# A change to a kernel

A Trainium2 kernel in raw Bass for eight cores. Each change is traced through the code before it is run; then its result is given, and at the end why.

## The inputs

From the reference program:

~~~python
kernel_name = 'mk_sandwich_d1_jaxref_1024_826f98'
def setup_inputs(seed: int = 0):
    np.random.seed(seed)
    _w = jnp.asarray
    def _L0_attn_setup():
        import math
        import jax, jax.numpy as jnp
        import numpy as np
        N_HEAD = 16
        STEP_DIM = 4
        def _make_mask(T):
            m = jnp.tril(jnp.ones((T, T), dtype=jnp.float32))
            cols = jnp.arange(T)
            keep_col = cols % STEP_DIM != STEP_DIM - 1
            return m * keep_col[None, :].astype(jnp.float32)
        key = jax.random.key(seed)
        ks = jax.random.split(key, 9)
        B, T, C = (2, 2048, 1024)
        s = 1.0 / math.sqrt(C)
        return {'x': jax.random.normal(ks[0], (B, T, C), dtype=jnp.float32), 'Wq': jax.random.normal(ks[1], (C, C), dtype=jnp.float32) * s, 'bq': jnp.zeros((C,), dtype=jnp.float32), 'Wk': jax.random.normal(ks[2], (C, C), dtype=jnp.float32) * s, 'bk': jnp.zeros((C,), dtype=jnp.float32), 'Wv': jax.random.normal(ks[3], (C, C), dtype=jnp.float32) * s, 'bv': jnp.zeros((C,), dtype=jnp.float32), 'Wp': jax.random.normal(ks[4], (C, C), dtype=jnp.float32) * s, 'bp': jnp.zeros((C,), dtype=jnp.float32)}
    _L0_attn_in = _L0_attn_setup()
    def _L0_ffn_setup():
        import jax, jax.numpy as jnp
        import numpy as np
        NUM_OPS, B, T, D = (8, 8, 512, 1024)
        key = jax.random.key(seed)
        k1, k2, k3, k4 = jax.random.split(key, 4)
        x = jax.random.normal(k1, (B, T, D), dtype=jnp.float32)
        W = jax.random.normal(k2, (NUM_OPS, D, D), dtype=jnp.float32) * 0.02
        b = jnp.zeros((NUM_OPS, D), dtype=jnp.float32)
        logits = 0.001 * jax.random.normal(k3, (NUM_OPS,), dtype=jnp.float32)
        u = jax.random.uniform(k4, (NUM_OPS,), dtype=jnp.float32, minval=1e-06, maxval=1.0 - 1e-06)
        return {'x': x, 'W': W, 'b': b, 'logits': logits, 'u': u}
    _L0_ffn_in = _L0_ffn_setup()
    _d = {
        "L0_attn_x": _L0_attn_in["x"],
        "L0_attn_Wq": _L0_attn_in["Wq"],
        "L0_attn_bq": _L0_attn_in["bq"],
        "L0_attn_Wk": _L0_attn_in["Wk"],
        "L0_attn_bk": _L0_attn_in["bk"],
        "L0_attn_Wv": _L0_attn_in["Wv"],
        "L0_attn_bv": _L0_attn_in["bv"],
        "L0_attn_Wp": _L0_attn_in["Wp"],
        "L0_attn_bp": _L0_attn_in["bp"],
        "L0_ffn_W": _L0_ffn_in["W"],
        "L0_ffn_b": _L0_ffn_in["b"],
        "L0_ffn_logits": _L0_ffn_in["logits"],
        "L0_ffn_u": _L0_ffn_in["u"],
    }
    _x0 = _d["L0_attn_x"]
    _d["L0_attn_x"] = jax.random.normal(jax.random.fold_in(jax.random.key(seed), 1), (4, 4096, 1024), dtype=_x0.dtype)
    del _x0
    return _d
~~~

## The kernel

This version passes the check below. Parts that the changes do not touch are left out, as marked.

~~~python
import numpy as np
import ml_dtypes
import concourse.bass as bass
import concourse.mybir as mybir
from concourse.bass_utils import run_bass_kernel_spmd
from concourse.bass_core_rust import IndirectOffsetOnAxis
F32 = mybir.dt.float32
BF16 = mybir.dt.bfloat16
I32 = mybir.dt.int32
AF = mybir.ActivationFunctionType
ALU = mybir.AluOpType
AX = mybir.AxisListType
B, T, C, H, D = 4, 4096, 1024, 16, 64
KT = 3072
TQ = 2048
NT = 4
EPS = 1e-5
SBUF_LOW = 2176
SBUF_HIGH = 229368
LOG8 = float(np.log(8.0))
BAND = 86
N0 = [0, 84, 170, 256, 340, 426]
DIAG = [[0], [1], [2, 5], [3, 4]]
def host_masks(r):
    m = np.zeros((128, 6, BAND), dtype=np.float32)
    for j in range(6):
        key = 128 * j + np.arange(128)
        pos = 4 * (key // 3) + key % 3
        query = 2 * (N0[j] + np.arange(BAND)) + r
        m[:, j, :] = pos[:, None] <= query[None, :]
    return np.ascontiguousarray(m.reshape(128, 6 * BAND))
def steps_of(t):
    full = [[(c, 0, 512, 0)] for c in range(6 * t)]
    diag = []
    for js in DIAG:
        off, parts = 0, []
        for j in js:
            parts.append((6 * t + j, N0[j], 512 - N0[j], off))
            off += 512 - N0[j]
        diag.append(parts)
    return full + diag
STEPS = []
FIRST, LAST = [], []
for _t in range(NT):
    for _hp in range(8):
        FIRST.append(len(STEPS) // 2)
        STEPS += [(8 * _t + _hp, parts) for parts in steps_of(_t)]
        LAST.append(len(STEPS) // 2 - 1)
NP = len(STEPS) // 2
BASE = [FIRST[8 * t] for t in range(NT)]
COUNT = [LAST[8 * t + 7] + 1 - FIRST[8 * t] for t in range(NT)]
def masked(s):
    k, parts = STEPS[s]
    return parts[0][0] >= 6 * (k // 8)
def unit_us(u):
    return {"K": 1.32, "Q": 1.73, "V": 1.73, "N": 0.4, "C": 0.2, "O": 1.73, "F": 1.73}[u[0]]
def proj_units(n):
    q = [("Q", n, e) for e in range(8)]
    k0, k1 = [[("K", g, e) for e in range(8)] for g in (2 * n, 2 * n + 1)]
    v0, v1 = [[("V", g, sc, eh) for sc in range(3) for eh in range(2)] for g in (2 * n, 2 * n + 1)]
    k0 = k0[:3] + [("N", "Q", n, 0)] + k0[3:6] + [("N", "Q", n, 1)] + k0[6:]
    v0 = v0[:3] + [("N", "K", 2 * n, 0)] + v0[3:5] + [("N", "K", 2 * n, 1)] + v0[5:]
    v1 = v1[:2] + [("N", "K", 2 * n + 1, 0)] + v1[2:4] + [("N", "K", 2 * n + 1, 1)] + v1[4:] + [("C", n)]
    return q + k0 + v0 + k1 + v1
def lead_units():
    t = [("T", i) for i in range(10)]
    k0, k1 = [[("K", g, e) for e in range(8)] for g in (0, 1)]
    q = [("Q", 0, e) for e in range(8)]
    v0, v1 = [[("V", g, sc, eh) for sc in range(3) for eh in range(2)] for g in (0, 1)]
    nk, nq = [("N", "K", g, h) for g in range(2) for h in range(2)], [("N", "Q", 0, h) for h in range(2)]
    out = t[:3] + k0[:6] + t[3:4] + k0[6:] + t[4:6] + k1[:5] + nk[:1] + k1[5:] + nk[1:2]
    out += v0[:1] + t[6:7] + v0[1:2] + nk[2:3] + v0[2:3] + t[7:8] + v0[3:4] + nk[3:] + v0[4:5] + t[8:9] + v0[5:] + t[9:]
    out += q + v1[:1] + nq[:1] + v1[1:3] + nq[1:] + v1[3:5] + [("C", 0)] + v1[5:]
    return out
def post_units():
    o = [[("O", s, eh) for eh in range(2)] for s in range(16)]
    f = [[("F", s, eh) for eh in range(2)] for s in range(16)]
    mid = o[0] + o[1]
    for s in range(2, 12):
        mid += o[s] + f[s - 2]
    mid += f[10] + f[11]
    end = o[12] + o[13] + o[14] + f[12] + o[15] + f[13] + f[14] + f[15]
    return mid, end
def spread(units, first, count):
    total = sum(unit_us(u) for u in units)
    out, done = {}, 0.0
    for u in units:
        n = 8 if u[0] in "KQVOF" else 1
        for c in range(n):
            here = out.setdefault(first + int(count * done / total), [])
            if here and here[-1][0] == u:
                here[-1] = (u, here[-1][1], c + 1)
            else:
                here.append((u, c, c + 1))
            done += unit_us(u) / n
    return out
def whole(u):
    return (u, 0, 8 if u[0] in "KQVOF" else 1)
def step_us(s):
    return sum(w for _, _, w, _ in STEPS[s][1]) / 512
def clock(fills):
    begin, end, now = [], {}, 0.0
    for m in range(NP):
        begin.append(now)
        wide = step_us(2 * m) + step_us(2 * m + 1)
        pe = 0.2 + 0.22 * wide
        for u, c0, c1 in fills.get(m, []):
            pe += unit_us(u) * (c1 - c0) / whole(u)[2]
            end[u] = now + pe
        pe += 0.1 + 0.44 * wide
        now += max(pe, 0.2 + 1.07 * wide)
    begin.append(now)
    return begin, end
def token_tiles():
    def kv(g):
        return [("kv", 384 * g + 128 * i, g % 2, 128 * i) for i in range(3)]
    def qt(n):
        return [("q", 512 * n + 128 * i, 2, 128 * i) for i in range(4)]
    out = kv(0) + kv(1) + qt(0)
    for n in range(1, 4):
        out += qt(n) + kv(2 * n) + kv(2 * n + 1)
    return out
TILES = token_tiles()
Q_TILE = [6, 10, 20, 30]
KV_TILE = [0, 3, 14, 17, 24, 27, 34, 37]
def make_order():
    ln = {i: [6.0, 8.7, 11.4, 24.0, 26.7, 29.4, 40.0, 42.7, 45.4, 48.1][i] for i in range(10)}
    come = {("K", 0, 0): 17.0, ("K", 0, 4): 25.0, ("V", 0, 0, 0): 44.0, ("Q", 0, 0): 57.0}
    lead, end, now = lead_units(), {}, 0.0
    for u in lead:
        if u[0] == "T":
            now = max(now, ln[u[1]] + 4.3)
        now = max(now, come.get(u, 0.0))
        now += 0.8 if u[0] == "T" else unit_us(u)
        end[u] = now
    lead_us = now + 1.0
    ln = {i: x - lead_us for i, x in ln.items()}
    end = {u: x - lead_us for u, x in end.items()}
    fills = {}
    for t in range(3):
        fills.update(spread(proj_units(t + 1), BASE[t], COUNT[t] * 0.94))
    mid, last = post_units()
    fills.update(spread(mid, BASE[3] + 1, COUNT[3] * 0.98))
    begin, fill_end = clock(fills)
    end.update(fill_end)
    end.update({u: begin[NP] + 17.0 + 2 * i for i, u in enumerate(last)})
    start = [begin[BASE[t]] for t in range(NT)] + [begin[NP]]
    ln.update({10 + i: end["Q", 0, 7] - 2.0 + 4.0 * i for i in range(4)})
    ln.update({14 + i: end["V", 1, 1, 1] + 5.0 + 4.0 * i for i in range(6)})
    for t in (0, 1):
        q_free, kv_free = end["Q", t + 1, 7], end["V", 2 * t + 2, 2, 1]
        ln.update({Q_TILE[t + 2] + i: max(q_free - 4.0, ln[Q_TILE[t + 2] - 1] + 4.0) + 4.2 * i for i in range(4)})
        ln.update({KV_TILE[2 * t + 4] + i: max(kv_free - 4.0, ln[KV_TILE[2 * t + 4] - 1] + 4.0) + 4.2 * i for i in range(3)})
        ln.update({KV_TILE[2 * t + 5] + i: start[t + 1] - 2.0 + 5.0 * i for i in range(3)})
    pe, dve, act, pool, sp = [], [], [], [], []
    for i, u in enumerate(lead):
        if u[0] == "T":
            pe.append((-200.0 + i, "turnin", u[1]))
        else:
            pe.append((-200.0 + i, "unit", whole(u)))
    for m in range(NP):
        pe.append((m, "qk", m))
        for i, u in enumerate(fills.get(m, [])):
            pe.append((m + 0.1 + 0.01 * i, "unit", u))
        pe.append((m + 1.5, "pv", m))
    for i, u in enumerate(last):
        pe.append((NP + 2.0 + i, "unit", whole(u)))
    squared = z_free = f_free = -200.0
    for u, x in end.items():
        if u[0] == "T":
            act.append((x + 0.1, "feature", u[1]))
        elif u[0] in "KQ":
            by_act = (u[1] // 2 if u[0] == "K" else u[1]) < 3
            (act if by_act else dve).append((x + 0.1, "evict", u))
        elif u[0] == "V":
            dve.append((x + 0.1, "evict", u))
        elif u[0] == "N":
            e4 = end[u[1], u[2], 4 * u[3] + 3]
            dve.append((max(e4 + 1.0, squared + 0.4), "square", u))
            squared = x
            dve.append((x + 0.1, "norm", u))
            if u[1:] in (("K", 3, 1), ("K", 5, 1), ("K", 7, 1), ("Q", 0, 1)):
                dve.append((x + 0.6, "bound", u[2] // 2))
        elif u[0] == "C":
            dve.append((x + 0.1, "cmax", u[1]))
            act.append((x + 0.6, "croot", u[1]))
            dve.append((x + 1.4, "negc", u[1]))
        elif u[0] == "O":
            late = 1.0 if x < start[4] else 0.4
            x = max(x, z_free)
            dve.append((x + 0.2, "zadd", u[1:]))
            if u[2] == 1:
                z_free = x + 1.2 + 5.6 * late
                dve.append((x + 1.2, "zstat", u[1]))
                act.append((x + 1.2 + 4.0 * late, "zroot", u[1]))
                dve.append((x + 1.2 + 5.5 * late, "x1", u[1]))
                act.append((x + 1.2 + 10.0 * late, "x1root", u[1]))
                dve.append((x + 1.2 + 11.5 * late, "ln3", u[1]))
                sp.append((x + 1.2 + 12.5 * late, "turn", u[1]))
        elif u[0] == "F":
            late = 1.0 if x < start[4] else 0.4
            x = max(x, f_free)
            dve.append((x + 0.2, "fadd", u[1:]))
            if u[2] == 1:
                f_free = x + 1.2 + 6.1 * late
                dve.append((x + 1.2, "fstat", u[1]))
                act.append((x + 1.2 + 4.0 * late, "froot", u[1]))
                dve.append((x + 1.2 + 6.0 * late, "final", u[1]))
                sp.append((x + 1.2 + 9.0 * late, "store", u[1]))
                if u[1] + 4 < 16:
                    sp.append((x + 1.2 + 12.0 * late, "resid", u[1] + 4))
    for s in range(4):
        sp.append((start[3] - 1.0 + 0.01 * s, "resid", s))
    for i in range(40):
        x = ln[i]
        dve.append((x, "stats", i))
        if i < 10:
            act.append((x + 2.0, "rstd", i))
            dve.append((x + 3.3, "apply", i))
        else:
            act.append((x + 2.4, "rstd", i))
            dve.append((x + 4.3, "apply", i))
            sp.append((x + 5.3, "feature", i))
            if i + 3 < 40:
                sp.append((x + 5.4, "token", i + 3))
    sp.append((-400.0, "consts", 0))
    for i in range(10):
        sp.append((-399.0 + i, "token", i))
    sp.append((-396.5, "consts", 1))
    for i in range(3):
        sp.append((-250.0 + i, "token", 10 + i))
    dve.append((-400.0, "fixed", 0))
    act.append((-400.0, "warm", 0))
    act.append((ln[9] + 3.0, "gumbel", 0))
    dve.append((ln[9] + 12.0, "select", 0))
    dve.append((ln[39] + 4.4, "ones", 0))
    for m in range(NP):
        for a in range(2):
# ... lines 239 to 256 left out
PE_Q, DVE_Q, ACT_Q, POOL_Q, SP_Q = make_order()
def numbers(queue, *kinds):
    out = {}
    for _, kind, key in queue:
        if kind in kinds:
            out[key] = len(out) + 1
    return out
UNITS = [part[0] for _, kind, part in PE_Q if kind == "unit" and part[1] == 0]
UNIT_N = {u: i + 1 for i, u in enumerate(UNITS)}
EVD_N = numbers(DVE_Q, "evict")
EVA_N = numbers(ACT_Q, "evict")
SQ_N = numbers(DVE_Q, "square")
SQUARES = list(SQ_N)
NORM_N = numbers(DVE_Q, "norm")
MASK_N = numbers(POOL_Q, "mask")
ZADD_N = numbers(DVE_Q, "zadd")
FADD_N = numbers(DVE_Q, "fadd")
def build_nc():
    nc = bass.Bass("TRN2", target_bir_lowering=False, dynamic_dma_scratch_size=2048)
    xq_d = nc.dram_tensor("xq", [TQ, C], F32, kind="ExternalInput").ap()
    xkv_d = nc.dram_tensor("xkv", [KT, C], F32, kind="ExternalInput").ap()
    wq_d = nc.dram_tensor("wq", [C, C], F32, kind="ExternalInput").ap()
    wk_d = nc.dram_tensor("wk", [C, C], F32, kind="ExternalInput").ap()
    wv_d = nc.dram_tensor("wv", [C, C], F32, kind="ExternalInput").ap()
    wp_d = nc.dram_tensor("wp", [C, C], F32, kind="ExternalInput").ap()
    bq_d = nc.dram_tensor("bq", [128, 8], F32, kind="ExternalInput").ap()
    bk_d = nc.dram_tensor("bk", [128, 8], F32, kind="ExternalInput").ap()
    bv_d = nc.dram_tensor("bv", [1, C], F32, kind="ExternalInput").ap()
    bp_d = nc.dram_tensor("bp", [1, C], F32, kind="ExternalInput").ap()
    wf_d = nc.dram_tensor("wf", [8 * C, C], F32, kind="ExternalInput").ap()
    bf_d = nc.dram_tensor("bf", [8, C], F32, kind="ExternalInput").ap()
    lu_d = nc.dram_tensor("lu", [1, 16], F32, kind="ExternalInput").ap()
    mk_d = nc.dram_tensor("mk", [128, 6 * BAND], F32, kind="ExternalInput").ap()
    out_d = nc.dram_tensor("out", [TQ, C], F32, kind="ExternalOutput").ap()
    zscr_d = nc.dram_tensor("zscr", [32, C], F32, kind="Internal").ap()
# ... lines 292 to 306 left out
    def sb(name, shape, dt):
        size = int(np.prod(shape[1:])) * (2 if dt == BF16 else 4)
        place[name] = top[0]
        top[0] += (size + 31) // 32 * 32
        assert top[0] <= SBUF_HIGH
        return nc.alloc_sbuf_tensor_at(name, shape, dt, offset=place[name])
    def over(name, shape, dt, home, skip=0):
        return nc.alloc_sbuf_tensor_at(name, shape, dt, offset=place[home] + skip)
    Ksb = sb("Ksb", [128, 8, 8, 384], BF16)
    Vsb = sb("Vsb", [128, 24, 1040], BF16)
    QY = sb("QY", [128, NT, 8, 512], BF16)
    wkb = sb("wkb", [128, 8, C], BF16)
    wqb = sb("wqb", [128, 8, C], BF16)
    wvb = sb("wvb", [128, 8, C], BF16)
# ... lines 321 to 356 left out
    wpb = over("wpb", [128, 8, C], BF16, "wqb")
    wfb = over("wfb", [128, 8, C], BF16, "wkb")
    bpb = over("bpb", [128, C], F32, "wvb")
    bfb = over("bfb", [128, C], F32, "wvb", 4096)
# ... lines 361 to 366 left out
    sps = [nc.alloc_psum_tensor(f"sps{i}", [128, 2, 512], F32) for i in range(2)]
    yab = nc.alloc_psum_tensor("yab", [128, 1024], F32)
    pj = [nc.alloc_psum_tensor(f"pj{i}", [128, 512], F32) for i in range(2)]
    def sem(name):
        return nc.alloc_semaphore(name=name)
    s_lead = [sem(f"s_lead{i}") for i in range(10)]
    s_tok = [sem(f"s_tok{i}") for i in range(3)]
    s_turnin = sem("s_turnin")
    s_feat = sem("s_feat")
    s_cbf = sem("s_cbf")
    s_const = sem("s_const")
    s_lu = sem("s_lu")
    s_bv = sem("s_bv")
    s_w = {(n, h): sem(f"s_{n}{h}") for n in ("wk", "wq", "wv", "wp") for h in range(2)}
    s_mk = sem("s_mk")
    s_wf = [sem(f"s_wf{c}") for c in range(8)]
    s_bf = sem("s_bf")
    s_bp = sem("s_bp")
    s_fm = [sem(f"s_fm{i}") for i in range(2)]
    s_fixed = sem("s_fixed")
    s_gum = sem("s_gum")
    s_warm = sem("s_warm")
    s_sel = sem("s_sel")
    s_bn = sem("s_bn")
    s_stat = sem("s_stat")
    s_logv = sem("s_logv")
    s_rstd = sem("s_rstd")
    s_apply = sem("s_apply")
    s_unit = sem("s_unit")
    s_evd = sem("s_evd")
    s_eva = sem("s_eva")
    s_sq = sem("s_sq")
    s_norm = sem("s_norm")
    s_bnd = sem("s_bnd")
    s_cmax = sem("s_cmax")
    s_clog = sem("s_clog")
    s_croot = sem("s_croot")
    s_negc = sem("s_negc")
    s_qk = sem("s_qk")
    s_exp = sem("s_exp")
    s_mask = sem("s_mask")
    s_pv = sem("s_pv")
    s_ycopy = sem("s_ycopy")
    s_zrow = [sem(f"s_zrow{i}") for i in range(2)]
    s_zinv = sem("s_zinv")
    s_zout = sem("s_zout")
    s_zback = sem("s_zback")
    s_ynorm = sem("s_ynorm")
    s_res = [sem(f"s_res{i}") for i in range(4)]
    s_zadd = sem("s_zadd")
    s_zbn = sem("s_zbn")
    s_zstat = sem("s_zstat")
    s_zlog = sem("s_zlog")
    s_zroot = sem("s_zroot")
    s_x1 = sem("s_x1")
    s_xbn = sem("s_xbn")
    s_xstat = sem("s_xstat")
    s_xlog = sem("s_xlog")
    s_xroot = sem("s_xroot")
    s_ln3 = sem("s_ln3")
    s_turn = [sem(f"s_turn{i}") for i in range(2)]
    s_fadd = sem("s_fadd")
    s_fbn = sem("s_fbn")
    s_fstat = sem("s_fstat")
    s_flog = sem("s_flog")
    s_froot = sem("s_froot")
    s_fin = sem("s_fin")
    s_done = sem("s_done")
    s_out = [sem(f"s_out{i}") for i in range(4)]
    def evicted(u):
        if u[0] in "KQV":
            return (s_eva, EVA_N[u]) if u in EVA_N else (s_evd, EVD_N[u])
        if u[0] == "N":
            return s_norm, NORM_N[u]
        if u[0] == "C":
            return s_cmax, u[1] + 1
        return (s_zadd, ZADD_N[u[1:]]) if u[0] == "O" else (s_fadd, FADD_N[u[1:]])
    def fm_view(i):
        _, _, slot, col = TILES[i]
        return fm[slot][:, :, col:col + 128]
    def x_of(i):
        return xs_lead[i] if i < 10 else xs_in[i % 3]
    def turn_bank(i):
        return sps[i % 2][:, (i // 2) % 2, :].bitcast(BF16).rearrange("p (c f) -> p c f", c=8)
    def tensor_engine():
        PE = nc.tensor
        def wait_tiles(first, count):
            if first < 10:
                PE.wait_ge(s_feat, first + count)
            else:
                for i in (first + count - 2, first + count - 1):
                    PE.wait_ge(s_fm[i % 2], 16 * (i // 2 - 4))
        def turnin(i):
            PE.wait_ge(s_apply, i + 1)
            if i >= 4:
                PE.wait_ge(s_feat, i - 3)
            for c in range(8):
                mm = PE.transpose(turn_bank(i)[:, c, :], tok[i % 2][:, 128 * c:128 * c + 128], cbf[:, 160:288])
            mm.then_inc(s_turnin, 1)
        def unit(part):
            u, c0, c1 = part
            n = UNIT_N[u]
            ps = pj[n % 2]
            if n > 2 and c0 == 0:
                free_sem, free_n = evicted(UNITS[n - 3])
                PE.wait_ge(free_sem, free_n)
            if u[0] == "K":
                _, g, e = u
                if e == 0 and c0 == 0:
                    wait_tiles(KV_TILE[g], 3)
                if g == 0 and e % 4 == 0:
                    PE.wait_ge(s_w["wk", e // 4], 16)
                for c in range(c0, c1):
                    mm = PE.matmul(ps[:, 0:384], wkb[:, c, 128 * e:128 * e + 128], fm[g % 2][:, c, :],
                                   start=(c == 0), stop=(c == 7))
            elif u[0] == "Q":
                _, t, e = u
                if e == 0 and c0 == 0:
                    wait_tiles(Q_TILE[t], 4)
                for c in range(c0, c1):
                    if t == 0 and e == 0 and c % 4 == 0:
                        PE.wait_ge(s_w["wq", c // 4], 16)
                    mm = PE.matmul(ps[:], wqb[:, c, 128 * e:128 * e + 128], fmQ[:, c, :],
                                   start=(c == 0), stop=(c == 7))
            elif u[0] == "V":
                _, g, sc, eh = u
                for c in range(c0, c1):
                    if (g, sc, eh) == (0, 0, 0) and c % 4 == 0:
                        PE.wait_ge(s_w["wv", c // 4], 16)
                    mm = PE.matmul(ps[:], fm[g % 2][:, c, 128 * sc:128 * sc + 128],
                                   wvb[:, c, 512 * eh:512 * eh + 512], start=(c == 0), stop=(c == 7))
            elif u[0] == "N":
                w = 384 if u[1] == "K" else 512
                PE.wait_ge(s_sq, SQ_N[u])
                for j in range(4):
                    mm = PE.matmul(ps[32 * j:32 * j + 32, 0:w], cbf[:, 0:32], ksq[:, w * j:w * j + w],
                                   start=True, stop=True, tile_position=(0, 32 * j))
            elif u[0] == "C":
                PE.wait_ge(s_bnd, 4 * (u[1] + 1))
                mm = PE.matmul(ps[:, 0:8], cbf[:, 32:160], prodm[:], start=True, stop=True)
            elif u[0] == "O":
                _, s, eh = u
                t, j = s // 4, s % 4
                if j == 0 and eh == 0 and c0 == 0:
                    PE.wait_ge(s_ynorm, 16 * (t + 1))
                for c in range(c0, c1):
                    if s == 0 and eh == 0 and c % 4 == 0:
                        PE.wait_ge(s_w["wp", c // 4], 16)
                    mm = PE.matmul(ps[:], QY[:, t, c, 128 * j:128 * j + 128],
                                   wpb[:, c, 512 * eh:512 * eh + 512], start=(c == 0), stop=(c == 7))
            else:
                _, s, eh = u
                if eh == 0 and c0 == 0:
                    PE.wait_ge(s_turn[s % 2], 16 * (s // 2 + 1))
                for c in range(c0, c1):
                    if s == 0 and eh == 0:
                        PE.wait_ge(s_wf[c], 16)
                    mm = PE.matmul(ps[:], ln3T[s % 2][:, c, :],
                                   wfb[:, c, 512 * eh:512 * eh + 512], start=(c == 0), stop=(c == 7))
            if c1 == whole(u)[2]:
                mm.then_inc(s_unit, 1)
        def qk(m):
            for s in (2 * m, 2 * m + 1):
                k, parts = STEPS[s]
                t, hp = k // 8, k % 8
                if s == 2 * FIRST[8 * t]:
                    qk_ready(t)
                if s >= 2:
                    PE.wait_ge(s_exp, s - 1)
                for c, n0, w, off in parts:
                    g, kc = c // 3, 128 * (c % 3)
                    PE.matmul(sps[s % 2][:, 0, off:off + w], Ksb[0:64, g, hp, kc:kc + 128],
                              QY[0:64, t, hp, n0:n0 + w], start=True, stop=True, tile_position=(0, 0))
                    mm = PE.matmul(sps[s % 2][:, 1, off:off + w], Ksb[64:128, g, hp, kc:kc + 128],
                                   QY[64:128, t, hp, n0:n0 + w], start=True, stop=True, tile_position=(64, 0))
                mm.then_inc(s_qk, 1)
        def qk_ready(t):
            for u in (("K", 2 * t, 7), ("K", 2 * t + 1, 7), ("Q", t, 7)):
                ev_sem, ev_n = evicted(u)
                PE.wait_ge(ev_sem, ev_n)
        def pv(m):
            k, _ = STEPS[2 * m]
            t, hp = k // 8, k % 8
            if m == FIRST[k]:
                if hp == 0:
                    PE.wait_ge(s_evd, EVD_N["V", 2 * t + 1, 2, 1])
                if t == 3 and hp == 0:
                    PE.wait_ge(s_fixed, 4)
                if k > 0:
                    PE.wait_ge(s_ycopy, k)
            for s in (2 * m, 2 * m + 1):
                if masked(s):
                    PE.wait_ge(s_mask, MASK_N[s])
                else:
                    PE.wait_ge(s_exp, s + 1)
                _, parts = STEPS[s]
                for c, n0, w, off in parts:
                    first = s == 2 * FIRST[k]
                    final = s == 2 * LAST[k] + 1 and off + w == 428
                    for hd in range(2):
                        h = 2 * hp + hd
                        mm = PE.matmul(yab[0:65, 512 * hd + n0:512 * hd + n0 + w],
                                       Vsb[:, c, 65 * h:65 * h + 65], Pr[:, s % 4, hd, off:off + w],
                                       start=first, stop=final)
            mm.then_inc(s_pv, 1)
        PE.wait_ge(s_cbf, 16)
        for _, kind, key in PE_Q:
            if kind == "unit":
                unit(key)
            elif kind == "turnin":
                turnin(key)
            elif kind == "qk":
                qk(key)
            else:
                pv(key)
    def vector_engine():
        V = nc.vector
        def stats(i):
            x, st = x_of(i), lnst[:, i % 2, :]
            if i < 10:
                V.wait_ge(s_lead[i], 16)
            else:
                V.wait_ge(s_tok[i % 3], 16 * ((i - 10) // 3 + 1))
            V.bn_stats(out=st[:, 0:6], in_=x[:, 0:512]).then_inc(s_bn, 1)
            V.bn_stats(out=st[:, 6:12], in_=x[:, 512:1024]).then_inc(s_bn, 1)
            V.wait_ge(s_bn, 2 * i + 2)
            V.bn_aggr(out=st[:, 12:14], in_=st[:, 0:12]).then_inc(s_stat, 1)
        def apply(i):
            st = lnst[:, i % 2, :]
            V.wait_ge(s_rstd, i + 1)
            if i >= 12:
                V.wait_ge(s_fm[i % 2], 16 * (i // 2 - 5))
            elif i >= 2:
                V.wait_ge(s_turnin, i - 1)
            V.tensor_scalar(out=tok[i % 2][:], in0=x_of(i)[:], scalar1=st[:, 12:13], scalar2=st[:, 15:16],
                            op0=ALU.subtract, op1=ALU.mult).then_inc(s_apply, 1)
        def evict(u):
            ps = pj[UNIT_N[u] % 2]
            V.wait_ge(s_unit, UNIT_N[u])
            if u[0] == "V":
                _, g, sc, eh = u
                if u == ("V", 0, 0, 0):
                    V.wait_ge(s_bv, 16)
                dst = Vsb[:, 3 * g + sc, :].rearrange("p (h c) -> p h c", c=65)[:, 8 * eh:8 * eh + 8, 0:64]
                V.tensor_tensor(out=dst, in0=ps[:].rearrange("p (h c) -> p h c", c=64),
                                in1=bvb[:, 512 * eh:512 * eh + 512].rearrange("p (h c) -> p h c", c=64),
                                op=ALU.add).then_inc(s_evd, 1)
# ... lines 614 to 621 left out
        def square(u):
            _, what, n, half = u
            ev_sem, ev_n = evicted((what, n, 4 * half + 3))
            V.wait_ge(ev_sem, ev_n)
            if SQ_N[u] > 1:
                V.wait_ge(s_unit, UNIT_N[SQUARES[SQ_N[u] - 2]])
            if what == "K":
                src = Ksb[:, n, 4 * half:4 * half + 4, :].rearrange("p e f -> p (e f)")
                V.tensor_tensor(out=ksq[:, 0:1536], in0=src, in1=src, op=ALU.mult).then_inc(s_sq, 1)
            else:
                src = QY[:, n, 4 * half:4 * half + 4, :].rearrange("p e f -> p (e f)")
                V.tensor_tensor(out=ksq[:], in0=src, in1=src, op=ALU.mult).then_inc(s_sq, 1)
        def norm(u):
            _, what, n, half = u
            ps = pj[UNIT_N[u] % 2]
            V.wait_ge(s_unit, UNIT_N[u])
            if what == "K":
                V.reduce_max(out=nkm[:, half, n:n + 1], in_=ps[:, 0:384], axis=AX.X).then_inc(s_norm, 1)
            else:
                V.reduce_max(out=nqm[:, half:half + 1], in_=ps[:], axis=AX.X).then_inc(s_norm, 1)
        def bound(n):
            V.wait_ge(s_norm, max(NORM_N["N", "K", 2 * n + 1, 1], NORM_N["N", "Q", n, 1]))
            V.reduce_max(out=dgt[:, 0:2], in_=nkm[:, :, 0:2 * n + 2], axis=AX.X).then_inc(s_bnd, 1)
            V.wait_ge(s_bnd, 4 * n + 1)
            V.tensor_tensor(out=dgt[:, 2:4], in0=dgt[:, 0:2], in1=nqm[:], op=ALU.mult).then_inc(s_bnd, 1)
            V.wait_ge(s_bnd, 4 * n + 2)
            for h in range(2):
                V.tensor_scalar(out=prodm[:, 4 * h:4 * h + 4], in0=cfs[:, 16 + 4 * h:20 + 4 * h],
                                scalar1=dgt[:, 2 + h:3 + h], scalar2=None, op0=ALU.mult).then_inc(s_bnd, 1)
        def cmax(n):
            V.wait_ge(s_unit, UNIT_N["C", n])
            V.tensor_scalar(out=cc[:], in0=pj[UNIT_N["C", n] % 2][:, 0:8], scalar1=1e-12, scalar2=None,
                            op0=ALU.max).then_inc(s_cmax, 1)
        def negate(n):
            V.wait_ge(s_croot, n + 1)
            V.tensor_scalar(out=negc[:, 8 * n:8 * n + 8], in0=cc[:], scalar1=0.5, scalar2=-1.0,
                            op0=ALU.add, op1=ALU.mult).then_inc(s_negc, 1)
# ... lines 659 to 678 left out
        def ycopy(k):
            V.wait_ge(s_pv, LAST[k] + 1)
            if k >= 2:
                V.wait_ge(s_ynorm, 2 * k - 2)
            V.tensor_copy(out=yev[k % 2][:], in_=yab[0:65, :]).then_inc(s_ycopy, 1)
        def zinv(k):
            V.wait_ge(s_zrow[k % 2], 16 * (k // 2 + 1))
            V.reciprocal(out=zi[:, k % 2, :], in_=zr[:, k % 2, :]).then_inc(s_zinv, 1)
        def ynorm(k):
            t, hp = k // 8, k % 8
            V.wait_ge(s_zback, 16 * (k + 1))
            V.tensor_tensor(out=QY[0:64, t, hp, :], in0=yev[k % 2][0:64, 0:512], in1=zb[:, 0:512],
                            op=ALU.mult).then_inc(s_ynorm, 1)
            V.tensor_tensor(out=QY[64:128, t, hp, :], in0=yev[k % 2][0:64, 512:1024], in1=zb[:, 512:1024],
                            op=ALU.mult).then_inc(s_ynorm, 1)
        def zadd(key):
            s, eh = key
            u = ("O", s, eh)
            if u == ("O", 0, 0):
                V.wait_ge(s_bp, 16)
            V.wait_ge(s_unit, UNIT_N[u])
            if s > 0:
                V.wait_ge(s_x1, 2 * s - 1)
                V.wait_ge(s_zbn, 2 * s - 1 + eh)
            V.tensor_tensor(out=zf[:, 512 * eh:512 * eh + 512], in0=pj[UNIT_N[u] % 2][:],
                            in1=bpb[:, 512 * eh:512 * eh + 512], op=ALU.add).then_inc(s_zadd, 1)
        def zstat(s):
            st = zst[:, s % 2, :]
            for eh in range(2):
                V.wait_ge(s_zadd, ZADD_N[s, eh])
                V.bn_stats(out=st[:, 6 * eh:6 * eh + 6], in_=zf[:, 512 * eh:512 * eh + 512]).then_inc(s_zbn, 1)
            V.wait_ge(s_zbn, 2 * s + 2)
            V.bn_aggr(out=st[:, 12:14], in_=st[:, 0:12]).then_inc(s_zstat, 1)
        def x1(s):
            st, xt = zst[:, s % 2, :], xst[:, s % 2, :]
            V.wait_ge(s_zroot, s + 1)
            V.wait_ge(s_res[s % 4], 16 * (s // 4 + 1))
            V.scalar_tensor_tensor(out=xr[s % 4][:], in0=zf[:], scalar=st[:, 15:16], in1=xr[s % 4][:],
                                   op0=ALU.mult, op1=ALU.add).then_inc(s_x1, 1)
            V.tensor_tensor(out=sml[:, s % 4, 0:1], in0=st[:, 12:13], in1=st[:, 15:16], op=ALU.mult).then_inc(s_x1, 1)
            V.wait_ge(s_x1, 2 * s + 1)
            for eh in range(2):
                V.bn_stats(out=xt[:, 6 * eh:6 * eh + 6], in_=xr[s % 4][:, 512 * eh:512 * eh + 512]).then_inc(s_xbn, 1)
            V.wait_ge(s_xbn, 2 * s + 2)
            V.bn_aggr(out=xt[:, 12:14], in_=xt[:, 0:12]).then_inc(s_xstat, 1)
        def layer3(s):
            xt = xst[:, s % 2, :]
            V.wait_ge(s_xroot, s + 1)
            if s > 0:
                V.wait_ge(s_turn[(s - 1) % 2], 16 * ((s - 1) // 2 + 1))
            V.tensor_scalar(out=ln3[:], in0=xr[s % 4][:], scalar1=xt[:, 12:13], scalar2=xt[:, 15:16],
                            op0=ALU.subtract, op1=ALU.mult).then_inc(s_ln3, 1)
        def fadd(key):
            s, eh = key
            u = ("F", s, eh)
            if u == ("F", 0, 0):
                V.wait_ge(s_bf, 16)
            V.wait_ge(s_unit, UNIT_N[u])
            if s > 0:
                V.wait_ge(s_fin, 2 * s - 1)
            V.tensor_tensor(out=ff[:, 512 * eh:512 * eh + 512], in0=pj[UNIT_N[u] % 2][:],
                            in1=bfb[:, 512 * eh:512 * eh + 512], op=ALU.add).then_inc(s_fadd, 1)
        def fstat(s):
            st = fst[:, s % 2, :]
            for eh in range(2):
                V.wait_ge(s_fadd, FADD_N[s, eh])
                V.bn_stats(out=st[:, 6 * eh:6 * eh + 6], in_=ff[:, 512 * eh:512 * eh + 512]).then_inc(s_fbn, 1)
            V.wait_ge(s_fbn, 2 * s + 2)
            V.bn_aggr(out=st[:, 12:14], in_=st[:, 0:12]).then_inc(s_fstat, 1)
        def final(s):
            st, x = fst[:, s % 2, :], xr[s % 4]
            V.wait_ge(s_froot, s + 1)
            V.scalar_tensor_tensor(out=x[:], in0=ff[:], scalar=st[:, 15:16], in1=x[:],
                                   op0=ALU.mult, op1=ALU.add).then_inc(s_fin, 1)
            V.scalar_tensor_tensor(out=sml[:, s % 4, 1:2], in0=st[:, 12:13], scalar=st[:, 15:16],
                                   in1=sml[:, s % 4, 0:1], op0=ALU.mult, op1=ALU.add).then_inc(s_fin, 1)
            V.wait_ge(s_fin, 2 * s + 2)
            V.tensor_scalar(out=x[:], in0=x[:], scalar1=sml[:, s % 4, 1:2], scalar2=None,
                            op0=ALU.subtract).then_inc(s_done, 1)
# ... lines 758 to 790 left out
            elif kind == "ynorm":
                ynorm(key)
            elif kind == "zadd":
                zadd(key)
            elif kind == "zstat":
                zstat(key)
            elif kind == "x1":
                x1(key)
            elif kind == "ln3":
                layer3(key)
            elif kind == "fadd":
                fadd(key)
            elif kind == "fstat":
                fstat(key)
            else:
                final(key)
    def scalar_engine():
        A = nc.scalar
        def rstd(i):
            st = lnst[:, i % 2, :]
            A.wait_ge(s_stat, i + 1)
            A.activation(out=st[:, 14:15], in_=st[:, 13:14], func=AF.Ln, bias=cst[:, 0:1],
                         scale=1.0).then_inc(s_logv, 1)
            A.wait_ge(s_logv, i + 1)
            A.activation(out=st[:, 15:16], in_=st[:, 14:15], func=AF.Exp, scale=-0.5).then_inc(s_rstd, 1)
        def feature(i):
            A.wait_ge(s_turnin, i + 1)
            A.activation(out=fm_view(i), in_=turn_bank(i), func=AF.Copy).then_inc(s_feat, 1)
        def zroot(s):
            st = zst[:, s % 2, :]
            A.wait_ge(s_zstat, s + 1)
            A.activation(out=st[:, 14:15], in_=st[:, 13:14], func=AF.Ln, bias=cst[:, 0:1],
                         scale=1.0).then_inc(s_zlog, 1)
            A.wait_ge(s_zlog, s + 1)
            A.activation(out=st[:, 15:16], in_=st[:, 14:15], func=AF.Exp, scale=-0.5).then_inc(s_zroot, 1)
        def x1root(s):
            st = xst[:, s % 2, :]
            A.wait_ge(s_xstat, s + 1)
            A.activation(out=st[:, 14:15], in_=st[:, 13:14], func=AF.Ln, bias=cst[:, 0:1],
                         scale=1.0).then_inc(s_xlog, 1)
            A.wait_ge(s_xlog, s + 1)
            A.activation(out=st[:, 15:16], in_=st[:, 14:15], func=AF.Exp, scale=-0.5).then_inc(s_xroot, 1)
        def froot(s):
            st = fst[:, s % 2, :]
            A.wait_ge(s_fstat, s + 1)
            A.activation(out=st[:, 14:15], in_=st[:, 13:14], func=AF.Ln, bias=cst[:, 0:1],
                         scale=1.0).then_inc(s_flog, 1)
            A.wait_ge(s_flog, s + 1)
            A.activation(out=st[:, 15:16], in_=st[:, 14:15], func=AF.Exp, scale=-0.5).then_inc(s_froot, 1)
        def evict(u):
            ps = pj[UNIT_N[u] % 2]
            if u == ("K", 0, 0):
                A.wait_ge(s_const, 48)
            A.wait_ge(s_unit, UNIT_N[u])
            if u[0] == "K":
                _, g, e = u
                A.activation(out=Ksb[:, g, e, :], in_=ps[:, 0:384], func=AF.Identity,
                             bias=bkc[:, e:e + 1], scale=1.0).then_inc(s_eva, 1)
            else:
                _, t, e = u
                A.activation(out=QY[:, t, e, :], in_=ps[:], func=AF.Identity,
                             bias=bqc[:, e:e + 1], scale=1.0).then_inc(s_eva, 1)
        def croot(n):
            A.wait_ge(s_cmax, n + 1)
            A.activation(out=cc[:], in_=cc[:], func=AF.Ln).then_inc(s_clog, 1)
            A.wait_ge(s_clog, n + 1)
            A.activation(out=cc[:], in_=cc[:], func=AF.Exp, scale=0.5, bias=cst[:, 1:2]).then_inc(s_croot, 1)
        def exp(s):
            k, parts = STEPS[s]
            wide = sum(w for _, _, w, _ in parts)
            if s == 2 * FIRST[k] and k % 8 == 0:
                A.wait_ge(s_negc, k // 8 + 1)
            A.wait_ge(s_qk, s + 1)
            if s >= 4:
                A.wait_ge(s_pv, s // 2 - 1)
            A.activation(out=Pr[:, s % 4, :, 0:wide], in_=sps[s % 2][:, :, 0:wide], func=AF.Exp,
                         bias=negc[:, k:k + 1], scale=0.125).then_inc(s_exp, 1)
        for _, kind, key in ACT_Q:
            if kind == "warm":
                A.wait_ge(s_fixed, 2)
                A.activation(out=gt[:, 0:1], in_=cst[:, 0:1], func=AF.Ln).then_inc(s_warm, 1)
            elif kind == "feature":
                feature(key)
            elif kind == "gumbel":
                A.wait_ge(s_lu, 16)
                A.wait_ge(s_warm, 1)
                A.activation(out=gt[:, 0:8], in_=lub[:, 8:16], func=AF.Ln).then_inc(s_gum, 1)
                A.wait_ge(s_gum, 1)
                A.activation(out=gt[:, 8:16], in_=gt[:, 0:8], func=AF.Ln, scale=-1.0).then_inc(s_gum, 1)
            elif kind == "rstd":
                rstd(key)
            elif kind == "evict":
                evict(key)
            elif kind == "croot":
                croot(key)
            elif kind == "exp":
                exp(key)
            elif kind == "zroot":
                zroot(key)
            elif kind == "x1root":
                x1root(key)
            else:
                froot(key)
    def pool_engine():
        G = nc.gpsimd
        def load(name, dst, src, h):
            G.dma_start(out=dst[:, :, 512 * h:512 * h + 512],
                        in_=src[:, 512 * h:512 * h + 512].rearrange("(c p) f -> p c f", p=128)
                        ).then_inc(s_w[name, h], 16)
        def mask(s):
            k, parts = STEPS[s]
            G.wait_ge(s_exp, s + 1)
            for i, (c, _, _, off) in enumerate(parts):
                j = c - 6 * (k // 8)
                view = Pr[:, s % 4, :, off:off + BAND]
                op = G.tensor_tensor(out=view, in0=view, in1=mk[:, j:j + 1, :].broadcast_to([128, 2, BAND]),
                                     op=ALU.mult)
            op.then_inc(s_mask, 1)
        def load_rows(name, dst, src, h):
            G.dma_start(out=dst[:, 4 * h:4 * h + 4, :],
                        in_=src[512 * h:512 * h + 512, :].rearrange("(c p) f -> p c f", p=128)
                        ).then_inc(s_w[name, h], 16)
        for _, kind, key in POOL_Q:
            if kind == "weights":
                load("wk", wkb, wk_d, 0)
                load("wk", wkb, wk_d, 1)
                G.wait_ge(s_w["wk", 1], 16)
                load_rows("wv", wvb, wv_d, 0)
                load_rows("wv", wvb, wv_d, 1)
                G.wait_ge(s_w["wv", 1], 16)
                load_rows("wq", wqb, wq_d, 0)
                load_rows("wq", wqb, wq_d, 1)
                G.dma_start(out=mk[:].rearrange("p j f -> p (j f)"), in_=mk_d).then_inc(s_mk, 16)
                G.wait_ge(s_mk, 16)
            elif kind == "mask":
                mask(key)
            elif kind == "wp":
                G.wait_ge(s_unit, UNIT_N["Q", 3, 7])
                load_rows("wp", wpb, wp_d, 0)
                load_rows("wp", wpb, wp_d, 1)
            elif kind == "wf":
                G.wait_ge(s_sel, 8)
                G.wait_ge(s_unit, UNIT_N["K", 7, 7])
                for c in range(8):
                    G.indirect_dma_start(out=wfb[:, c, :], out_offset=None, in_=wf_d,
                                         in_offset=IndirectOffsetOnAxis(gcol[:, c:c + 1], 0)
                                         ).then_inc(s_wf[c], 16)
            else:
                G.wait_ge(s_unit, UNIT_N["V", 7, 2, 1])
                G.indirect_dma_start(out=bfb[:], out_offset=None, in_=bf_d,
                                     in_offset=IndirectOffsetOnAxis(gidx[:, 0:1], 0)).then_inc(s_bf, 16)
    def sync_engine():
        S = nc.sync
        def token(i):
            what, row, _, _ = TILES[i]
            src = xkv_d if what == "kv" else xq_d
            if i < 10:
                if i == 3:
                    S.wait_ge(s_w["wk", 0], 16)
                if i == 6:
                    S.wait_ge(s_w["wv", 0], 16)
                S.dma_start(out=x_of(i)[:], in_=src[row:row + 128, :]).then_inc(s_lead[i], 16)
            else:
                if i == 10:
                    S.wait_ge(s_w["wq", 0], 16)
                S.wait_ge(s_apply, i - 2 if i >= 13 else i % 3 + 1)
                S.dma_start(out=x_of(i)[:], in_=src[row:row + 128, :]).then_inc(s_tok[i % 3], 16)
        def feature(i):
            what, row, slot, _ = TILES[i]
            S.wait_ge(s_apply, i + 1)
            if what == "q" and row >= 512:
                S.wait_ge(s_unit, UNIT_N["Q", row // 512 - 1, 7])
            if what == "kv" and row >= 768:
                S.wait_ge(s_unit, UNIT_N["V", row // 384 - 2, 2, 1])
            S.dma_start(out=fm_view(i), in_=tok[i % 2][:], transpose=True).then_inc(s_fm[i % 2], 16)
        for _, kind, key in SP_Q:
            if kind == "token":
                token(key)
            elif kind == "consts" and key == 0:
                S.dma_start(out=cbf[:], in_=cbf_c).then_inc(s_cbf, 16)
            elif kind == "consts":
                S.dma_start(out=lub[:], in_=lu_d[0].partition_broadcast(128)).then_inc(s_lu, 16)
                S.dma_start(out=cfs[:], in_=cf_c).then_inc(s_const, 16)
                S.dma_start(out=bqc[:], in_=bq_d).then_inc(s_const, 16)
                S.dma_start(out=bkc[:], in_=bk_d).then_inc(s_const, 16)
                S.dma_start(out=bvb[:], in_=bv_d[0].partition_broadcast(128)).then_inc(s_bv, 16)
            elif kind == "feature":
                feature(key)
            elif kind == "zrow":
                S.wait_ge(s_ycopy, key + 1)
                S.dma_start(out=zr[:, key % 2, :], in_=yev[key % 2][64:65, :]).then_inc(s_zrow[key % 2], 16)
            elif kind == "zout":
                S.wait_ge(s_zinv, key + 1)
                S.dma_start(out=zscr_d[key].rearrange("(p f) -> p f", p=128),
                            in_=zi[:, key % 2, :]).then_inc(s_zout, 16)
            elif kind == "zback":
                S.wait_ge(s_zout, 16 * (key + 1))
                if key > 0:
                    S.wait_ge(s_ynorm, 2 * key)
                S.dma_start(out=zb[:], in_=zscr_d[key].partition_broadcast(64)).then_inc(s_zback, 16)
            elif kind == "biases":
                S.wait_ge(s_unit, UNIT_N["V", 7, 2, 1])
                S.dma_start(out=bpb[:], in_=bp_d[0].partition_broadcast(128)).then_inc(s_bp, 16)
            elif kind == "resid":
                if key == 0:
                    S.wait_ge(s_unit, UNIT_N["V", 7, 2, 1])
                if key >= 4:
                    S.wait_ge(s_out[key % 4], 16 * (key // 4))
                S.dma_start(out=xr[key % 4][:], in_=xq_d[128 * key:128 * key + 128, :]).then_inc(s_res[key % 4], 16)
            elif kind == "turn":
                S.wait_ge(s_ln3, key + 1)
                if key >= 2:
                    S.wait_ge(s_unit, UNIT_N["F", key - 2, 1])
                S.dma_start(out=ln3T[key % 2][:], in_=ln3[:], transpose=True).then_inc(s_turn[key % 2], 16)
            else:
                S.wait_ge(s_done, key + 1)
                S.dma_start(out=out_d[128 * key:128 * key + 128, :], in_=xr[key % 4][:]).then_inc(s_out[key % 4], 16)
        for i in range(4):
            S.wait_ge(s_out[i], 64)
    tensor_engine()
    vector_engine()
    scalar_engine()
    pool_engine()
    sync_engine()
    return nc
_NC_CACHE = {}
def _get_nc():
    if "nc" not in _NC_CACHE:
        _NC_CACHE["nc"] = build_nc()
    return _NC_CACHE["nc"]
def kernel(L0_attn_x, L0_attn_Wq, L0_attn_bq, L0_attn_Wk, L0_attn_bk,
# ... lines 1022 to 1024 left out
    wq = np.ascontiguousarray(np.asarray(L0_attn_Wq, dtype=np.float32))
    wk = np.ascontiguousarray(np.asarray(L0_attn_Wk, dtype=np.float32))
    wv = np.ascontiguousarray(np.asarray(L0_attn_Wv, dtype=np.float32))
    wp = np.ascontiguousarray(np.asarray(L0_attn_Wp, dtype=np.float32))
# ... lines 1029 to 1043 left out
    for core in range(8):
        b, r = core // 2, core % 2
        xb = x[b]
        in_maps.append({
            "xq": np.ascontiguousarray(xb[r::2]),
            "xkv": np.ascontiguousarray(xb.reshape(T // 4, 4, C)[:, 0:3, :].reshape(KT, C)),
            "wq": wq, "wk": wk, "wv": wv, "wp": wp,
            "bq": bq_c, "bk": bk_c, "bv": bv_r, "bp": bp_r,
            "wf": wf, "bf": bf, "lu": lu, "mk": masks[r],
# ... lines 1053 to 1061 left out
~~~

## The check

Each version is built for the chip and then run in the instruction-level simulator with its race detector on. The run must end, and the outputs must be finite and agree with the reference within bounds. A version can fail by a data race, a semaphore race, a deadlock, NaN or inf, wrong values, a read of memory that it has not written, or a refusal by the build. The simulator fills memory that was never written with NaN and refuses most reads of bytes that still belong to an earlier tile.

## Change 1, to the kernel above

~~~diff
--- before.py
+++ after.py
@@ -124,8 +124,8 @@
 Q_TILE = [6, 10, 20, 30]
 KV_TILE = [0, 3, 14, 17, 24, 27, 34, 37]
 def make_order():
-    ln = {i: [6.0, 8.7, 11.4, 24.0, 26.7, 29.4, 40.0, 42.7, 45.4, 48.1][i] for i in range(10)}
-    come = {("K", 0, 0): 17.0, ("K", 0, 4): 25.0, ("V", 0, 0, 0): 44.0, ("Q", 0, 0): 57.0}
+    ln = {i: [6.0, 8.7, 11.4, 18.5, 21.2, 23.9, 34.0, 36.7, 39.4, 42.1][i] for i in range(10)}
+    come = {("K", 0, 0): 18.0, ("V", 0, 0, 0): 36.0, ("Q", 0, 0): 53.0}
     lead, end, now = lead_units(), {}, 0.0
     for u in lead:
         if u[0] == "T":
@@ -474,9 +474,9 @@
                 _, g, e = u
                 if e == 0 and c0 == 0:
                     wait_tiles(KV_TILE[g], 3)
-                if g == 0 and e % 4 == 0:
-                    PE.wait_ge(s_w["wk", e // 4], 16)
                 for c in range(c0, c1):
+                    if (g, e) == (0, 0) and c % 4 == 0:
+                        PE.wait_ge(s_w["wk", c // 4], 16)
                     mm = PE.matmul(ps[:, 0:384], wkb[:, c, 128 * e:128 * e + 128], fm[g % 2][:, c, :],
                                    start=(c == 0), stop=(c == 7))
             elif u[0] == "Q":
@@ -893,10 +893,6 @@
                 froot(key)
     def pool_engine():
         G = nc.gpsimd
-        def load(name, dst, src, h):
-            G.dma_start(out=dst[:, :, 512 * h:512 * h + 512],
-                        in_=src[:, 512 * h:512 * h + 512].rearrange("(c p) f -> p c f", p=128)
-                        ).then_inc(s_w[name, h], 16)
         def mask(s):
             k, parts = STEPS[s]
             G.wait_ge(s_exp, s + 1)
@@ -912,8 +908,8 @@
                         ).then_inc(s_w[name, h], 16)
         for _, kind, key in POOL_Q:
             if kind == "weights":
-                load("wk", wkb, wk_d, 0)
-                load("wk", wkb, wk_d, 1)
+                load_rows("wk", wkb, wk_d, 0)
+                load_rows("wk", wkb, wk_d, 1)
                 G.wait_ge(s_w["wk", 1], 16)
                 load_rows("wv", wvb, wv_d, 0)
                 load_rows("wv", wvb, wv_d, 1)
~~~

### Trace

1. The diff, hunk by hunk.
   - `make_order`: the model times `ln` of token tiles 3 to 9 move earlier. `come` loses `("K",0,4)` and changes for K, V and Q. These numbers feed the sort keys of the DVE, ACT and SP queues.
   - PE `unit`, K branch: the waits on `s_w["wk", h]` move from output column (`e % 4`) to contraction chunk (`c % 4`) of unit ("K",0,0).
   - Pool: `load` is removed.
   - Pool: both halves of `wkb` now come by `load_rows`, with `s_w["wk",0]` and `s_w["wk",1]` still incremented by 16 each.

2. Does the row split match the new waits? `load_rows` h=0 writes `dst[:, 0:4, :]` from rows 0 to 511, and h=1 writes `dst[:, 4:8, :]` from rows 512 to 1023. The rearrange `"(c p) f -> p c f"` gives [128, 4, 1024] on both sides. Unit K(0,0) waits for half 0 at c=0 and half 1 at c=4. `lead_units` puts `k0[:6]` before any other K unit, so K(0,0) is the first reader of `wkb`, and the later K units follow both waits on PE. A DMA's full 16 means that all its data landed, by the Trainium skill's page "DMA: Bandwidth & Descriptors". Every byte is covered.

3. Does anything else use `load` or depend on the old halves? Pool's remaining `load_rows` calls are for wv, wq and wp, and `load_rows` is defined before the queue loop. SP `token(3)` waits for `s_w["wk",0]` at 16 and Pool waits for `s_w["wk",1]` at 16; both are still reached, once each. The casting fp32 to bf16 transfer stays on the Pool queue, and the operand shapes are those `wvb` already takes.

4. The end of `make_order` is left out, so its sort is unseen. The entries carry model times, and without sorting DVE would begin with the unit evictions, ahead of the stats that feed them. So the queues are taken in time order. Subtracting `lead_us` shifts all lead entries equally and does not change that order.

5. The new lead clock, run by hand (before the shift):
   - T0 ends 11.1, T1 13.8, T2 16.5.
   - K(0,0) starts at 18.0 and ends 19.32; K(0,5) ends 25.92.
   - T3 ends 26.72, K(0,6) 28.04, K(0,7) 29.36, T4 30.16, T5 30.96.
   - K(1,0) to K(1,4) end 32.28 to 37.56; N(K,0,0) 37.96; K(1,7) 41.92; N(K,0,1) 42.32.
   - V(0,0,0) ends 44.05, T6 44.85, V(0,0,1) 46.58, N(K,1,0) 46.98, V(0,1,0) 48.71, T7 49.51.

   DVE `apply` times are `ln + 3.3`: apply 3 to 5 at 21.8, 24.5, 27.2; apply 6 to 9 at 37.3, 40.0, 42.7, 45.4.

6. Are the statistics slots `lnst[:, i % 2, :]` still safe? stats(5) at 23.9 follows apply(3) at 21.8; stats(8) at 39.4 follows apply(6) at 37.3; stats(9) at 42.1 follows apply(7) at 40.0. ACT's `rstd(i)` waits for `s_stat`, raised by stats(i) after apply(i-2). The reuse keeps its order.

7. Each `apply(i)` for 2 <= i < 12 waits `V.wait_ge(s_turnin, i - 1)`, which is met by turnin(i-2). apply(5) needs T3: T3 follows K(0,5) on PE, whose bank release is an ACT eviction, so it does not need anything behind apply(5). apply(7) needs T5, at 30.96 against 40.0. Both are consistent.

8. apply(8) at 42.7 needs `s_turnin >= 7`, hence T6, modelled at 44.85, later than the apply. Does T6 need DVE work behind apply(8)?
   - T6 waits for `s_apply >= 7` (apply 6, ahead at 37.3) and `s_feat >= 3`.
   - Before it on PE, N(K,0,1) needs its square at max(30.36, 37.96 + 0.4) = 38.36, which is ahead.
   - V(0,0,0) needs the eviction of the unit two earlier, K(1,7), on ACT at 42.02. ACT's rstd(8) at 41.4 needs stats(8) at 39.4, also ahead.

   So T6 can finish while DVE blocks, and this inversion resolves.

9. apply(9) at 45.4 needs `s_turnin >= 8`, hence T7. What does T7 require on PE? The printed order is `v0[:1] + t[6:7] + v0[1:2] + nk[2:3] + v0[2:3] + t[7:8]`, so T7 follows V(0,0,0), T6, V(0,0,1), N(K,1,0) and V(0,1,0). Each unit with n > 2 waits for `evicted(UNITS[n - 3])`, the unit two places earlier in the same `pj[n % 2]` bank:
   - V(0,0,1) waits for the norm of N(K,0,1), DVE at 42.42: ahead.
   - N(K,1,0) waits for its square at max(37.24, 42.32 + 0.4) = 42.72 and for the eviction of V(0,0,0) at 44.15: both ahead.
   - V(0,1,0) waits for the eviction of V(0,0,1), a DVE entry (`dve.append((x + 0.1, "evict", u))`) at 46.68: behind apply(9).

10. Following that: DVE holds at apply(9) until turnin(7) raises `s_turnin` to 8. PE reaches V(0,1,0) before turnin(7) and holds on `s_evd` at `EVD_N["V",0,0,1]`. Only DVE's later evict raises that value. VectorE's queue is strict FIFO and MATMULs stay in program order, by the Trainium skill's page "TensorE: Matmul & The Clock Gate"; in any case these are waits in each engine's own instruction stream. The cycle is closed: DVE apply(9) -> PE T7 -> PE V(0,1,0) -> DVE evict V(0,0,1) -> behind apply(9).

11. Is this new rather than an error of the method? With the old numbers: K(0,3) ends 22.28, `come` holds K(0,4) to 25.0, K(0,5) ends 27.64, T3 29.1, T5 34.5, N(K,0,1) 45.86, V(0,0,0) 47.59, T6 48.39, V(0,0,1) 50.12. Its eviction stood at 50.22 and apply(9) at 48.1 + 3.3 = 51.4, so the eviction came first. The edit reverses these two: 46.68 against 45.4.

12. Weighing: the weight reload is correctly covered, and the slots and semaphores close. The reordered DVE queue contains a cycle that does not depend on timing, since every wait in it is fixed by queue order. One unseen link is the sort, which the time-keyed entries imply. Forecast: the run stops in the lead phase with DVE and PE waiting on each other.

Verdict before the run: it deadlocks (chance of passing: 4 in 100).

### Result

The version deadlocked.

~~~text
DeadlockException: Deadlock detected!
simulate(): machine quiescent with 5 timeline(s) still parked — deadlock:
  Core 0: PE waits for DVE, DVE waits for PE.
  Core 0: PE is stuck at I-358 (EventSemaphore, just before kernel.py:496): s_evd (Sem150) is 1 and must be >= 2. DVE I-5182 (TensorTensor, kernel.py:611) would add 1, but comes 3 instructions after I-5179, where DVE is stuck; 70 more instructions would add to it.
  Core 0: DVE is stuck at I-5179 (EventSemaphore, just before kernel.py:601): s_turnin (Sem113) is 7 and must be >= 8. PE I-376 (Matmult, kernel.py:464) would add 1, but comes 18 instructions after I-358, where PE is stuck; 2 more instructions would add to it.
  Core 0: PL is stuck at I-8467 (EventSemaphore, just before kernel.py:902): s_exp (Sem160) is 0 and must be >= 1. ACT I-6807 (Activation, kernel.py:866) would add 1, but comes 44 instructions after I-6763, where ACT is stuck; 415 more instructions would add to it.
  Core 0: ACT is stuck at I-6763 (EventSemaphore, just before kernel.py:818): s_turnin (Sem113) is 7 and must be >= 8. PE I-376 (Matmult, kernel.py:464) would add 1, but comes 18 instructions after I-358, where PE is stuck; 2 more instructions would add to it.
  Core 0: SP is stuck at I-8836 (EventSemaphore, just before kernel.py:961): s_apply (Sem148) is 9 and must be >= 11. DVE I-5180 (TensorScalarPtr, kernel.py:601) would add 1, but comes 1 instruction after I-5179, where DVE is stuck; 30 more instructions would add to it.
~~~

## Trying a fix

Step 10 found it: DVE I-5179 is apply(9)'s wait for s_turnin 8; PE I-358 is V(0,1,0)'s wait for s_evd 2. The new ln[9], 42.1, sets it off. A repair must key apply(9) after the 46.68 eviction; moving ln[9] keeps the row loads.

~~~diff
--- before.py
+++ after.py
@@ -125,5 +125,5 @@
 KV_TILE = [0, 3, 14, 17, 24, 27, 34, 37]
 def make_order():
-    ln = {i: [6.0, 8.7, 11.4, 18.5, 21.2, 23.9, 34.0, 36.7, 39.4, 42.1][i] for i in range(10)}
+    ln = {i: [6.0, 8.7, 11.4, 18.5, 21.2, 23.9, 34.0, 36.7, 39.4, 44.6][i] for i in range(10)}
     come = {("K", 0, 0): 18.0, ("V", 0, 0, 0): 36.0, ("Q", 0, 0): 53.0}
     lead, end, now = lead_units(), {}, 0.0
~~~

apply(9) moves to 47.9, between the evictions of V(0,0,1) at 46.68 and V(0,1,0) at 48.81, as in the passing order. square N(K,1,1), 47.38, stays ahead. T9 still ends at 56.7, so later PE model times hold. rstd(9) moves to 46.6, gumbel to 47.6 and select to 56.6, after the V(0,2,1) eviction. apply(8) keeps the inversion that resolved. The left-out select and a later hidden cycle remain the risks, both small. Chance of passing: 90 in 100.

The patched version passed the check.

The pass confirms that moving `ln[9]` cures the cycle, with every row load of the change kept; the patched version was not run on a chip. It gives up 2.5 of the earlier model time of tile 9: stats(9), rstd(9), apply(9), `gumbel` and `select` are all keyed from `ln[9]` and move later by that much. The cause's "must key apply(9)" is too strong: in `lead_units`, `t[7:8]` placed directly after `v0[1:2]` would by the printed waits also break the cycle, untested. The forecast's worry over `select`, and the sort that its queue order assumes, rest on left-out lines.

## Why change 1 failed

The deciding rule comes from the code: each engine meets its waits in its own stream order, so a wait cannot be met if its producer, on the other engine, is itself behind a wait for a later entry of the first. In the kernel before the change, DVE reached the eviction of ("V",0,0,1) before apply(9), which protected the same lines. A chip would hang too, since no schedule satisfies both; the Trainium skill's hang page lists unsatisfiable semaphore waits as a cause.

The trace in hindsight. The forecast before the run was right. Steps 9 and 10 decided it, and both hold.

Step 4 is false in "DVE would begin with the unit evictions": the K evictions of groups 0 and 1 go to ACT, so the first DVE entry that the loop over `end` appends is the square of ("N","K",0,0). Its inference of a sort rested on left-out lines; the eviction's place behind the parked wait in the message fits the time order and settles that doubt for this pair.

The times of steps 5 and 11 recount correctly, including 50.22 against 51.4 in the passing kernel. The patched version restores that order with 46.68 against 47.9, and its pass bears the reading out. Step 8's inversion of apply(8) and T6 was left in place, and resolved as that step said.

To carry over. When model times that order per-engine queues are changed, check each pair of queue entries that swaps places: for a wait that now comes earlier, follow its producer on the other engine back through that engine's earlier waits, and see that none needs, directly or through a further engine, an entry now behind the wait.
